# A change to a kernel

A Trainium2 kernel in raw Bass. Each change is traced through the code before it is run; then its result is given, and at the end why.

## The inputs

The reference program's inputs, by name, type and shape:

~~~text
x: float32 [8, 256, 1024]
ctx_4096: float32 [8, 256, 1024]
L0_attn_w_qkv: float32 [1024, 1536]
L0_attn_w_o: float32 [1024, 1024]
L0_xattn_Wq: float32 [1024, 1024]
L0_xattn_bq: float32 [1024]
L0_xattn_Wk: float32 [1024, 1024]
L0_xattn_bk: float32 [1024]
L0_ffn_qweight: int32 [8, 1024, 32]
L0_ffn_lut4: float32 [1024, 16]
L0_ffn_lut8: float32 [1024, 256]
L0_ffn_bias: float32 [1024]
~~~

## The kernel

This version passes the check below. Parts that the changes do not touch are left out, as marked.

~~~python
import itertools
import math
from contextlib import ExitStack
import numpy as np
import concourse.bass as bass
from concourse import mybir
F32, F32R, I32 = mybir.dt.float32, mybir.dt.float32r, mybir.dt.int32
ALU, ACT, AX = mybir.AluOpType, mybir.ActivationFunctionType, mybir.AxisListType
P = 128
BATCH, SEQ, D = 8, 256, 1024
TOK = BATCH * SEQ
TILES = TOK // P
KT = D // P
HEADS, KVH, HD = 32, 8, 32
# ... lines 15 to 28 left out
GROUPS = TOK // GROUP
FULL = GROUPS - 1
# ... lines 31 to 44 left out
def decoder_layer(nc, x, x_cols, ctx_in, ctx_cols, w_qkv, w_o, wq, bq, wk, bk, qweight, lut4, bias, rope, out):
# ... lines 46 to 53 left out
    with top:
# ... lines 55 to 112 left out
        def rot_tile(n, t):
            return (rot if n < PAIRS * FULL else rot_last)[:, n % 2, t, :]
# ... lines 115 to 119 left out
        wo_hi, wo_lo, wo_in = parts(a2, "wo", [P, KT, D])
# ... lines 121 to 179 left out
            sem("att_lo_ready"))
        wo_done, wo_pair, y1_part, y1_stats, y1_mv, y1_var, y1_rstd, y1_ready = (
            sem("wo_done"), sem("wo_pair"), sem("y1_part"), sem("y1_stats"), sem("y1_mv"), sem("y1_var"), sem("y1_rstd"), sem("y1_ready"))
        y1_ld, x1_stored = sems("y1_ld", 2), sems("x1_stored", 2)
        wk_ld, b_ld, wk_hi_ready, wk_lo_ready = sems("wk_ld", 2), sem("b_ld"), sem("wk_hi_ready"), sem("wk_lo_ready")
        bhi_ready, blo_ready, b_part_step, bA_done, bA_ready, b_spread, cD_ready = (
            sem("bhi_ready"), sem("blo_ready"), sem("b_part_step"), sem("bA_done"), sem("bA_ready"),
            sem("b_spread"), sem("cD_ready"))
        m_done, m_hi_ready, m_lo_ready, u_done, urow_ready, ubc_ready = (
            sem("m_done"), sem("m_hi_ready"), sem("m_lo_ready"), sem("u_done"), sem("urow_ready"), sem("ubc_ready"))
        ctx_ld, x1_ld = sem("ctx_ld"), sems("x1_ld", GT)
        cx_hi_ready, cx_lo_ready = sem("cx_hi_ready"), sem("cx_lo_ready")
        cT_ld, cT_hi_ready, cT_lo_ready, cT_lo2_ready = (
            sem("cT_ld"), sem("cT_hi_ready"), sem("cT_lo_ready"), sem("cT_lo2_ready"))
        x1ps_ready, x1ps_free, x1T_hi_ready = sem("x1ps_ready"), sem("x1ps_free"), sem("x1T_hi_ready")
        acc_done, acc_free, k_hi_ready = sem("acc_done"), sem("acc_free"), sem("k_hi_ready")
        cu_ready, cu_free, s_ready, d_ready, p2T_hi_ready = (
            sem("cu_ready"), sem("cu_free"), sem("s_ready"), sem("d_ready"), sem("p2T_hi_ready"))
        s2_main, s2_done, nmax2_raw, nmax2_ready, exp2_done, rinv2_ready, p2T_done, p2T_ready = (
            sem("s2_main"), sem("s2_done"), sem("nmax2_raw"), sem("nmax2_ready"), sem("exp2_done"), sem("rinv2_ready"),
            sem("p2T_done"), sem("p2T_ready"))
        y2_stats, y2_mv, y2_var, y2_rstd, y2_ready, x2_stored = (
            sem("y2_stats"), sem("y2_mv"), sem("y2_var"), sem("y2_rstd"), sem("y2_ready"), sems("x2_stored", GT))
        f_ld, bias_ld, x2_ld = sem("f_ld"), sem("bias_ld"), sems("x2_ld", 2)
        x2ps_ready, x2T_hi_ready, x2T_lo_ready, x2b_ready, ffn_done = (
            sem("x2ps_ready"), sem("x2T_hi_ready"), sem("x2T_lo_ready"), sem("x2b_ready"), sem("ffn_done"))
        y3_part, y3_stats, y3_mv, y3_var, y3_rstd, y3_ready, out_stored = (
            sem("y3_part"), sem("y3_stats"), sem("y3_mv"), sem("y3_var"), sem("y3_rstd"), sem("y3_ready"),
            sems("out_stored", 2))
        PAIR_BANK = ((bank[0], bank[1]), (bank[2], bank[3]))
        VBANK = (bank[4], bank[5])
        FBANK = (bank[6], bank[7])
        ORDER = [(g, c) for g in range(FULL) for c in range(PAIRS + 1)]
        PARTS_OF = {(g, c): ((1, 1, 0, 1, 1, 1), (1, 2, 1, 1, 1, 1), (1, 2, 1, 1, 1, 2))[g][c] for g, c in ORDER}
        PART_END = dict(zip(ORDER, itertools.accumulate(PARTS_OF[at] for at in ORDER)))
        DECODED_AT = {b: next(i for i, at in enumerate(ORDER) if PART_END[at] >= 4 * b + 4) for b in range(EARLY)}
        SPREAD_AT = {b: next(i for i, at in enumerate(ORDER) if PART_END[at] >= 4 * b + 1) for b in range(EARLY)}
        F_TURN = {ORDER[i + 2]: b for b, i in DECODED_AT.items() if i + 2 < len(ORDER)}
        LUT_LOAD = {ORDER[i]: b + 1 for b, i in DECODED_AT.items()}
        PLANES_LOAD = {ORDER[i + 1]: b + 1 for b, i in SPREAD_AT.items()}
        SUB = 3 * KVH
        LAG = 3
        PV_LAG = LAG + 2
        OUT_LAG = PV_LAG + 0
        SBANK = (bank[0], bank[1], bank[2])
        TBANK = (bank[3], bank[4])
        OBANK = bank[5]
        WBANK = (bank[6], bank[7])
# ... lines 228 to 243 stand in the diff
            return (0, 1) if pos == 0 else (2, 3) if pos == 1 else (0, 1, 2, 3)
        def probT_used(b, k):
            return 2 * (KVH * b + k // 3) - (2 if k % 3 == 0 else 1)
        def keys_of(pos):
            return 2 * P if pos < 2 else P
        X1PS, ACC, SPS = (bank[2], bank[3]), (bank[4], bank[5]), (bank[6], bank[7])
        def key_use(it):
            return it - 1 if it else ACC_USES - 3
        def att_use(t, half, last):
            return KT - 1 + 2 * t + half + (1 if t == GT - 1 and not last else 0)
        def use_of(g, i):
            return ACC_USES * g + i + 1
        def acc_bank(a, i):
            return ACC[use_of(a, i) % 2]
        X2PS, YPS = (bank[2], bank[3]), ((bank[0], bank[1]), (bank[4], bank[5]))
        block = top.enter_context(nc.Block())
        def wait(eng, s, value):
            if not (isinstance(value, int) and value <= 0):
                eng.wait_ge(s, value)
        def wait_alone(eng, s, value):
            wait(eng, s, value)
            eng.nop(nofuse=True)
        @block.sync
        def _(sp):
            def load_x(g, kt):
                if g:
                    sp.wait_ge(x_used, KT * (g - 1) + kt + 1)
                sp.dma_start(x_in[:, kt, :], x_cols[g * KT + kt, :, :]).then_inc(xw_ld[kt], 16)
            def load_planes(b):
                sp.dma_start(planes[:, :, :], qweight[0:BITS, bass.ds(b * P, P), :].rearrange("q o w -> o q w"))\
                  .then_inc(planes_ld, 16)
            def load_lut(b):
                sp.dma_start(lut[:, :], lut4[bass.ds(b * P, P), :]).then_inc(lut_ld, 16)
            for kt in range(KT):
                sp.dma_start(w_in[:, 0, kt, :], w_qkv[:, 0, kt, :]).then_inc(xw_ld[kt], 16)
                load_x(0, kt)
            for c in range(1, PAIRS + 1):
                sp.dma_start(w_in[:, c, :, :], w_qkv[:, c, :, :]).then_inc(w_ld[c - 1], 16)
                if c == 1:
                    sp.dma_start(tab[:, :, :], rope[:, :, :]).then_inc(tab_ld, 16)
                    load_planes(0)
                    load_lut(0)
            for i, v in enumerate((bq, bk)):
                with nc.allow_non_contiguous_dma(reason="two short vectors, once"):
                    sp.dma_start(b_raw[:, i, :], v.rearrange("(t p) -> p t", p=P)).then_inc(b_ld, 16)
            def store_pair(g, c):
                store_rows(PAIRS * g + c, c, slice(g * GROUP, (g + 1) * GROUP))
            def store_item(i):
                _, c, e = ITEMS[i]
                store_rows(item_pair(i), c, slice(FULL * GROUP + e * SEQ, FULL * GROUP + (e + 1) * SEQ))
# ... lines 294 to 308 left out
            def decode_loads(at):
                if at in F_TURN:
                    store_f(F_TURN[at])
                if at in PLANES_LOAD:
                    sp.wait_ge(codes_ready, 2 * PLANES_LOAD[at])
                    load_planes(PLANES_LOAD[at])
                if at in LUT_LOAD:
                    sp.wait_ge(pick_step, PICKS * LUT_LOAD[at])
                    load_lut(LUT_LOAD[at])
# ... lines 318 to 330 left out
            for g in range(FULL):
# ... lines 332 to 334 left out
                for kt in range(KT):
                    load_x(g + 1, kt)
                decode_loads((g, PAIRS - 2))
                store_pair(g, PAIRS - 2)
                decode_loads((g, PAIRS - 1))
                for j in range(2):
                    store_v(g, j)
                if g < FULL - 1:
                    decode_loads((g, PAIRS))
                store_pair(g, PAIRS - 1)
                if g == 0:
                    sp.wait_ge(r_stored[0], 64 * 3)
                    sp.wait_ge(r_stored[1], 64 * 2)
                    sp.wait_ge(v_stored, 32)
                    for unit in range(3):
                        load_unit(0, unit, False)
            decode_loads((FULL - 1, PAIRS))
            store_v(FULL, 0)
            store_v(FULL, 1)
            def load_wo(kts):
                for kt in kts:
                    sp.dma_start(wo_in[:, kt, :], w_o[kt * P:(kt + 1) * P, :]).then_inc(wo_ld, 16)
            def load_wq(dts):
                for dt in dts:
                    sp.dma_start(wq_in[:, dt, :], wq[dt * P:(dt + 1) * P, :]).then_inc(wq_ld, 16)
            def load_y1(b, st):
                if not isinstance(b, int) or b:
                    sp.wait_ge(x1_stored[st], 16 * b)
                sp.dma_start(y1[:, st, :], xt[bass.ds(b * SEQ + st * P, P), :]).then_inc(y1_ld[st], 16)
            def store_x1(b, st):
                sp.wait_ge(y1_ready, 2 * b + st + 1)
                sp.dma_start(x1_scr[bass.ds(b * SEQ + st * P, P), :], y1[:, st, :]).then_inc(x1_stored[st], 16)
            sp.wait_ge(fps_ready, 2 * EARLY)
            load_unit(0, 3, False)
            store_f(EARLY - 1)
            load_wo((2, 3))
            load_unit(0, 4)
            store_item(2)
            store_item(3)
            load_unit(0, 5)
            store_item(4)
            sp.wait_ge(b_done, item_pair(5) + 1)
            load_wo((4, 5))
            load_unit(0, 6)
            store_item(5)
            load_wo((6, 7))
            store_item(6)
            sp.wait_ge(b_done, item_pair(7) + 1)
# ... lines 383 to 397 stand in the diff
                    load_wq(range(4, KT))
                    for slot in range(2):
                        sp.wait_ge(r_stored[slot], 64 * ((LAST_PAIRS + 1 - slot) // 2))
                    sp.wait_ge(v_stored, 32 * GROUPS)
                    for st in range(2):
                        load_y1(0, st)
                if age >= 2:
                    store_x1(b - 2, 1)
                load_unit(b, 4)
                if age >= 2:
                    load_y1(b - 1, 1)
                for unit in range(5, KVH):
                    load_unit(b, unit)
                store_x1(b - 1, 0)
                if not last:
                    load_unit(b + 1, 0)
                load_y1(b, 0)
                if not last:
                    load_unit(b + 1, 1)
            stage2_batch(1, 1, False)
            with sp.Fori(2, BATCH - 1) as b:
                stage2_batch(b, 2, False)
            stage2_batch(BATCH - 1, 2, True)
            def load_wk(m):
                if m >= 2:
                    sp.wait_ge(u_done, m - 1)
                    sp.wait_ge(m_done, 2 * (m - 1))
                sp.dma_start(wk_in[:, m % 2, :, :], wk[:, m * P:(m + 1) * P].rearrange("(t p) c -> p t c", p=P))\
                  .then_inc(wk_ld[m % 2], 16)
            def load_ctx(g):
                for t in range(GT):
                    sp.dma_start(cx_in[:, t, :], cx[bass.ds(g * GROUP + t * P, P), :]).then_inc(ctx_ld, 16)
            def load_cols(g, dst):
                for kt in range(KT):
                    sp.dma_start(dst[:, kt, :], ctx_cols[bass.ds(g * KT + kt, 1), :, :].rearrange("o p s -> p (o s)"))\
                      .then_inc(cT_ld, 16)
            def load_x1(g, t):
                if not isinstance(g, int) or g:
                    sp.wait_ge(x2_stored[t], 16 * g)
                sp.dma_start(x1_st[:, t, :], x1_scr[bass.ds(g * GROUP + t * P, P), :]).then_inc(x1_ld[t], 16)
            def store_x2(g, t):
                sp.wait_ge(y2_ready, GT * g + t + 1)
                sp.dma_start(x2_scr[bass.ds(g * GROUP + t * P, P), :], x1_st[:, t, :]).then_inc(x2_stored[t], 16)
            sp.wait_ge(pv_done, 2 * KVH * BATCH)
            load_wk(0)
            load_wk(1)
            load_cols(0, cT_first)
            store_x1(BATCH - 2, 1)
# ... lines 446 to 510 left out
        def _(pe):
# ... lines 512 to 516 left out
                for h in range(2):
                    for i in range(4):
                        kt = 4 * h + i
                        mm = nc.tensor.transpose(banks[h][:, i * P:(i + 1) * P], src[:, kt * P:(kt + 1) * P], ident[:, :])
                    mm.then_inc(ready, 1)
            def turn_f(b, banks=FBANK):
                pe.wait_ge(pick_step, PICKS * b + PICKS)
                wait(pe, f_lo_ready, 2 * b)
                turn(decode_tiles(b)[1][:, :].bitcast(F32), banks, fps_ready)
            def qk_pair(g, c):
                n = PAIRS * g + c
                wait(pe, r_ready, n - 1)
                for kt in range(KT):
                    if g == 0 and c == 0:
                        pe.wait_ge(w_lo_ready, kt + 1)
                    if g == 0 and c == 1 and kt % 4 == 0:
                        pe.wait_ge(w_lo_ready, KT + kt // 4 + 1)
                    if g == 0 and c > 1 and kt % 4 == 0:
                        pe.wait_ge(w_lo2_ready, 2 * (c - 2) + kt // 4 + 1)
                    if c == 0:
                        pe.wait_ge(x_lo_ready, KT * g + kt + 1)
                    for half in range(2):
                        cols = slice(half * P, (half + 1) * P)
                        mm = product(PAIR_BANK[n % 2][half][:, :], w_hi[:, c, kt, cols], w_lo[:, c, kt, cols],
                                     x_hi[:, kt, :], x_lo[:, kt, :], kt == 0, kt == KT - 1)
                        if kt == KT - 1:
                            mm.then_inc((a_done, b_done)[half], 1)
            def values(g):
                wait(pe, v_copied, 2 * g)
                for kt in range(KT):
                    if g == 0 and kt % 4 == 0:
                        pe.wait_ge(w_lo2_ready, 2 * (PAIRS - 2) + kt // 4 + 1)
                    for t in range(GT):
                        o = VBANK[t // 2][:, t % 2 * KCOLS:(t % 2 + 1) * KCOLS]
                        toks = slice(t * P, (t + 1) * P)
                        for ps in range(3):
                            mm = nc.tensor.matmul(o, (x_lo if ps == 2 else x_hi)[:, kt, toks],
                                                  (w_lo if ps == 1 else w_hi)[:, PAIRS, kt, :],
                                                  start=kt == 0 and ps == 0 and t % 2 == 0,
                                                  stop=kt == KT - 1 and ps == 2 and t % 2 == 1, skip_group_check=True)
                    mm.then_inc(x_used, 1)
            for at in ORDER:
                if at[1] < PAIRS:
                    qk_pair(*at)
                else:
                    values(at[0])
                if at == (0, 0):
                    pe.wait_ge(consts_step, 4)
# ... lines 565 to 571 stand in the diff
                    o = WBANK[i % 2][:, side * SEQ:(side + 1) * SEQ]
                    if i == 0 and m == 0:
                        pe.wait_ge(f_lo_ready, 2 * (EARLY - 1))
                    if i == 0 and m % 6 == 0:
                        pe.wait_ge(x_lo_ready, KT * FULL + kt + 1)
                    if i in (2, 3) and m == 0:
                        pe.wait_ge(v_copied, 2 * FULL + i - 1)
                    if i > 3 and m == 0:
                        pe.wait_ge(r_ready, item_pair(i - 2) + 1)
                    if what == "values":
                        t = 2 * e + side
                        mm = nc.tensor.matmul(o, (x_lo if ps == 2 else x_hi)[:, kt, t * P:(t + 1) * P],
                                              (w_lo if ps == 1 else w_hi)[:, PAIRS, kt, :], start=m == 0, stop=m == ITEM_MMS - 1,
                                              skip_group_check=True)
                    else:
                        mm = nc.tensor.matmul(o, (w_lo if ps == 2 else w_hi)[:, c, kt, side * P:(side + 1) * P],
                                              (x_lo if ps == 1 else x_hi)[:, kt, e * SEQ:(e + 1) * SEQ], start=m == 0,
                                              stop=m == ITEM_MMS - 1, skip_group_check=True)
                    if m == ITEM_MMS - 1:
                        mm.then_inc(x_used if what == "values" else b_done, 1)
            def turn_last(h):
                pe.wait_ge(pick_step, PICKS * EARLY)
                pe.wait_ge(f_lo_ready, 2 * (EARLY - 1) + h)
                src = decode_tiles(EARLY - 1)[1][:, :].bitcast(F32)
                for i in range(4):
                    mm = nc.tensor.transpose(OBANK[:, i * P:(i + 1) * P], src[:, (4 * h + i) * P:(4 * h + i + 1) * P], ident[:, :])
                mm.then_inc(fps_ready, 1)
            def scores(b, k):
                u, pos, unit = SUB * b + k, k % 3, k // 3
                slot, o = unit % SLOTS, SBANK[pos]
                if pos == 0:
                    pe.wait_ge(unit_ld[slot], 7 * 16 * (KVH // SLOTS * b + unit // SLOTS + 1))
                wait(pe, exp_done, u - 2)
                if isinstance(u, int) and u < 3:
                    pe.wait_ge(r_ready, PAIRS * FULL)
                hs, keys = heads_of(pos), keys_of(pos)
                t0 = P if pos < 2 else 0
                for i, h in enumerate(hs):
                    mm = nc.tensor.matmul(o[:, i * keys:(i + 1) * keys], q3[slot][:, h, t0:t0 + P],
                                     k3[slot][:, 0:keys], start=i == 0, stop=i == len(hs) - 1, skip_group_check=True)
                mm.then_inc(s_done, 1)
            def turn_probs(b, k):
                u, pos = SUB * b + k, k % 3
                pe.wait_ge(prob_ready, u + 1)
                if isinstance(u, int) and u < 2:
                    pe.wait_ge(v_copied, 2 * FULL)
                taken(b, k - 2)
                tb = TBANK[k % 2]
                blocks = [(t, i) for t in range(keys_of(pos) // P) for i in range(len(heads_of(pos)))]
                for at, (t, i) in enumerate(blocks):
                    c = i * keys_of(pos) + t * P
                    mm = nc.tensor.transpose(tb[:, at * P:(at + 1) * P], prob[:, k % 4, c:c + P], ident[:, :])
                mm.then_inc(pT_done, 1)
            def taken(b, k):
                if isinstance(b, int) and SUB * b + k < 0:
# ... lines 627 to 676 left out
            def project_step(b, k, age):
                i = k - WO_STEP
                part = WO[len(WO) * (i % SUB) // SUB:len(WO) * (i % SUB + 1) // SUB]
# ... lines 680 to 683 left out
            def stage2_batch(b, age):
                for k in range(SUB):
                    scores(b, k)
                    if age == 0 and TURN_LAST.get(k) == 0:
# ... lines 688 to 690 left out
                    if age == 0 and TURN_LAST.get(k) == 1:
# ... lines 692 to 697 left out
            def late(b, k, what):
                what(b - 1, k + SUB) if k < 0 else what(b, k)
# ... lines 700 to 885 left out
        def _(act):
# ... lines 887 to 905 left out
            def rope_high(n):
                act.wait_ge(r_ready, n + 1)
                copy(rot_tile(n, 1).bitcast(F32R), rot_tile(n, 0))
                copy(rot_tile(n, 3).bitcast(F32R), rot_tile(n, 2)).then_inc(r_hi_ready, 1)
            def values_out(g, j):
                act.wait_ge(x_used, KT * (g + 1) if g < FULL else KT * FULL + j + 1)
                wait(act, v_stored, 16 * (2 * g + j))
                copy(v_st[:, :, :].rearrange("p t c -> p (t c)"), (VBANK if g < FULL else WBANK)[j][:, :]).then_inc(v_copied, 1)
# ... lines 914 to 919 left out
            for g, c in ORDER:
# ... lines 921 to 923 left out
                if c < PAIRS:
                    rope_high(PAIRS * g + c)
                else:
                    for kt in range(4, KT):
                        x_high(g + 1, kt)
                    values_out(g, 0)
                if g == 0 and c < 3:
                    w_high(c + 3)
                if (g, c) in F_TURN:
                    f_high(F_TURN[g, c])
                if c == PAIRS:
                    values_out(g, 1)
            def exponent(b, k):
                u, pos = SUB * b + k, k % 3
                act.wait_ge(nmax_ready, u + 1)
                wait(act, pT_done, u - 3)
                wait(act, rinv_ready, u - 3)
                keys, n = keys_of(pos), len(heads_of(pos))
                for i in range(n):
                    mm = nc.scalar.activation(prob[:, k % 4, i * keys:(i + 1) * keys], SBANK[pos][:, i * keys:(i + 1) * keys],
                                              ACT.Exp, bias=nmax[:, k % 4, i:i + 1], scale=-1.0,
                                              accum_out=rsum[:, k % 4, i:i + 1])
                mm.then_inc(exp_done, 1)
            def probs_out(b, k):
                u, pos = SUB * b + k, k % 3
                if pos == 1:
                    return
                act.wait_ge(pT_done, u + 1)
                wait(act, pv_done, probT_used(b, k))
                copy(probT[:, k % 4, :], TBANK[k % 2][:, :]).then_inc(pT_act, 1)
            def att_high(b, pair):
                if isinstance(b, int) and b == 0 and pair == 0:
                    for slot in range(2):
                        act.wait_ge(r_stored[slot], 64 * ((PAIRS * FULL + 1 - slot) // 2))
                wait(act, att_ready, KVH * b + 2 * pair + 2)
                if pair < 3:
                    wait(act, wo_pair, 3 * b + pair - 2)
                else:
                    wait(act, wo_done, 4 * b)
                copy(att_hi[:, 2 * pair:2 * pair + 2, :].rearrange("p k s -> p (k s)"),
                     att[:, 2 * pair:2 * pair + 2, :].rearrange("p k s -> p (k s)")).then_inc(att_hi_ready, 1)
            def late(b, k, what):
                what(b - 1, k + SUB) if k < 0 else what(b, k)
            def wq_high(dt, half):
                one = lambda w: w[:, bass.ds(dt, 1), half * BANK:(half + 1) * BANK]
                copy(one(wq_hi), one(wq_in)).then_inc(wq_hi_ready, 1)
            def wo_high(kt):
                act.wait_ge(wo_ld, 16 * KT)
# ... lines 972 to 981 stand in the diff
                        exponent(b, k)
                    else:
                        exponent(b, k)
# ... lines 985 to 992 stand in the diff
                        wo_high(WO_STEPS[age, k])
                    if age and k in WQ_HIGH_STEP:
                        act.wait_ge(wq_ld, 16 * KT)
                        wq_high(b - 1, WQ_HIGH_STEP[k])
            stage2_batch(0, 0)
            stage2_batch(1, 1)
            with act.Fori(2, BATCH) as b:
                stage2_batch(b, 2)
            for k in range(SUB - LAG, SUB):
                probs_out(BATCH - 1, k)
            for pair in (2, 3):
                att_high(BATCH - 1, pair)
            for half in range(2):
                wq_high(KT - 1, half)
            act.wait_ge(b_ld, 32)
            copy(b_hl[:, :, :, 0], b_raw[:, :, :]).then_inc(bhi_ready, 1)
            def wk_high(m, slot, uses):
                act.wait_ge(wk_ld[slot], 16 * uses)
                copy(wk_hi[:, slot, :, :], wk_in[:, slot, :, :]).then_inc(wk_hi_ready, 1)
            def m_high(m, slot, half):
                act.wait_ge(m_done, 2 * m + half + 1)
                copy(m_hi[:, bass.ds(m, 1), half * BANK:(half + 1) * BANK],
                     bank[2 * slot + half][:, :].unsqueeze(1)).then_inc(m_hi_ready, 1)
            def u_row(m):
                act.wait_ge(u_done, m + 1)
                copy(b_rows[0:2, 0, bass.ds(m * P, P)], bank[6][0:2, 0:P]).then_inc(urow_ready, 1)
            wk_high(0, 0, 1)
            wk_high(1, 1, 1)
            act.wait_ge(b_spread, 1)
            copy(cD[:, :], OBANK[:, 0:1]).then_inc(cD_ready, 1)
            for m in range(KT - 1):
                if m == KT - 2:
                    act.wait_ge(fps_ready, 2 * (BATCH - 1))
                for half in range(2):
                    m_high(m, m % 2, half)
                if m == 0:
                    u_row(0)
                if m in F_FOLD:
                    f_high(*F_FOLD[m])
                u_row(m + 1)
                if m < KT - 2:
                    wk_high(m + 2, m % 2, m // 2 + 2)
            act.wait_ge(pick_step, PICKS * BATCH)
            for half in range(2):
                act.wait_ge(b_spread, half + 3)
                copy(u_bc[:, half * BANK:(half + 1) * BANK], WBANK[half][:, :]).then_inc(ubc_ready, 1)
            def ctx_high(g, kt, src):
                if kt == 0:
# ... lines 1041 to 1134 left out
        def _(dve):
# ... lines 1136 to 1151 left out
            def rope_pair(n, c, even, odd):
                ty, seqs = 0 if c == PAIRS - 1 else 2, 2 if n < PAIRS * FULL else 1
                if n < PAIRS * FULL:
# ... lines 1155 to 1157 left out
                if n == PAIRS * FULL:
# ... lines 1159 to 1166 left out
                if n < PAIRS * FULL:
# ... lines 1168 to 1173 left out
            def rope_item(i):
                o = WBANK[i % 2]
                rope_pair(item_pair(i), ITEMS[i][1], o[:, 0:SEQ], o[:, SEQ:2 * SEQ])
            def decode(b):
# ... lines 1178 to 1197 left out
                def leaf(o, i, after=0):
                    at = count[0]
                    count[0] += 1
                    def go():
                        if at == 0:
# ... lines 1203 to 1215 left out
                def choose(o, bit, other):
                    at = count[0]
                    count[0] += 1
                    def go():
                        wait_alone(dve, pick_step, PICKS * b + at)
# ... lines 1221 to 1250 left out
            def maxima(b, k):
                u, pos = SUB * b + k, k % 3
# ... lines 1253 to 1260 left out
            def inverse(b, k):
                u, n = SUB * b + k, len(heads_of(k % 3))
# ... lines 1263 to 1265 left out
            def probs_out(b, k):
                u, pos = SUB * b + k, k % 3
                if pos == 1:
                    dve.wait_ge(pT_done, u + 1)
                    wait(dve, pv_done, probT_used(b, k))
                    nc.vector.tensor_copy(probT[:, k % 4, :], TBANK[k % 2][:, :]).then_inc(pT_dve, 1)
            def out_unit(b, k, behind):
                unit = k // 3
                if k % 3 == 2:
                    dve.wait_ge(pv_done, 2 * (KVH * b + unit + 1))
                    if behind:
                        dve.wait_ge(att_hi_ready, 4 * (b - 1) + unit // 2 + 1)
                    nc.vector.tensor_copy(att[:, unit, :], OBANK[:, 0:SEQ]).then_inc(att_ready, 1)
            def att_low(b, pair):
                dve.wait_ge(att_hi_ready, 4 * b + pair + 1)
                flat = lambda w: w[:, 2 * pair:2 * pair + 2, :].rearrange("p k s -> p (k s)")
                low(flat(att_lo), flat(att), flat(att_hi)).then_inc(att_lo_ready, 1)
            def add_part(b, g):
                st, half = g // 2, g % 2
                cols = slice(half * BANK, (half + 1) * BANK)
                dve.wait_ge(wo_done, 4 * b + g + 1)
                if half == 0:
                    dve.wait_ge(y1_ld[st], 16 * b + 16)
                nc.vector.tensor_tensor(y1[:, st, cols], WBANK[g % 2][:, :], y1[:, st, cols], ALU.add).then_inc(y1_part, 1)
                dve.wait_ge(y1_part, 4 * b + g + 1)
                nc.vector.bn_stats(st1[:, st, half, :], y1[:, st, cols]).then_inc(y1_stats, 1)
                if half == 1:
                    wait_alone(dve, y1_stats, 4 * b + g + 1)
                    nc.vector.bn_aggr(mv1[:, st, :], st1[:, st, :, :].rearrange("p h s -> p (h s)")).then_inc(y1_mv, 1)
                    dve.wait_ge(y1_mv, 2 * b + st + 1)
                    nc.vector.tensor_scalar_add(rs1[:, st, 0:1], mv1[:, st, 1:2], EPS).then_inc(y1_var, 1)
            def normalise(b, st):
                dve.wait_ge(y1_rstd, 2 * b + st + 1)
                nc.vector.tensor_scalar(y1[:, st, :], y1[:, st, :], mv1[:, st, 0:1], rs1[:, st, 1:2], ALU.subtract,
                                        ALU.mult).then_inc(y1_ready, 1)
            def late(b, k, what, *more):
                what(b - 1, k + SUB, *more) if k < 0 else what(b, k, *more)
            def stage2_batch(b, age):
                for k in range(SUB):
                    maxima(b, k)
                    if age or k >= 1:
                        late(b, k - 1, inverse)
                    if k in ADD_STEP and ADD_STEP[k][0] <= age:
                        add_part(b - ADD_STEP[k][0], ADD_STEP[k][1])
                    if age or k >= LAG:
                        late(b, k - LAG, probs_out)
                    if k >= OUT_LAG:
                        out_unit(b, k - OUT_LAG, age > 0)
                    elif age:
# ... lines 1315 to 1324 stand in the diff
                        kt = WO_STEPS[age, k - 1]
                        dve.wait_ge(wo_hi_ready, kt + 1)
                        low(wo_lo[:, kt, :], wo_in[:, kt, :], wo_hi[:, kt, :]).then_inc(wo_lo_ready, 1)
                    if k in NORM_STEP and NORM_STEP[k][0] <= age:
                        normalise(b - NORM_STEP[k][0], NORM_STEP[k][1])
            stage2_batch(0, 0)
            stage2_batch(1, 1)
            with dve.Fori(2, BATCH) as b:
                stage2_batch(b, 2)
            inverse(BATCH - 1, SUB - 1)
            for k in range(SUB, SUB + OUT_LAG):
                if k - LAG < SUB:
                    probs_out(BATCH - 1, k - LAG)
                out_unit(BATCH - 1, k - OUT_LAG, True)
            for pair in (1, 2, 3):
                att_low(BATCH - 1, pair)
            add_part(BATCH - 2, 3)
            normalise(BATCH - 2, 1)
            dve.wait_ge(b_ld, 32)
            nc.vector.tensor_tensor(b_prod[:, :], b_raw[:, 0, :], b_raw[:, 1, :], ALU.mult).then_inc(b_part_step, 1)
            dve.wait_ge(bhi_ready, 1)
            low(b_hl[:, :, :, 1], b_raw[:, :, :], b_hl[:, :, :, 0]).then_inc(blo_ready, 1)
            dve.wait_ge(b_part_step, 1)
            nc.vector.tensor_reduce(b_part[:, :], b_prod[:, :], axis=AX.X, op=ALU.add).then_inc(b_part_step, 1)
            def wk_low(m, slot):
                dve.wait_ge(wk_hi_ready, m + 1)
                low(wk_lo[:, slot, :, :], wk_in[:, slot, :, :], wk_hi[:, slot, :, :]).then_inc(wk_lo_ready, 1)
            def m_low(m, slot, half):
                dve.wait_ge(m_hi_ready, 2 * m + half + 1)
                row = lambda w: w[:, bass.ds(m, 1), half * BANK:(half + 1) * BANK]
                low(row(m_lo), bank[2 * slot + half][:, :].unsqueeze(1), row(m_hi)).then_inc(m_lo_ready, 1)
            wk_low(0, 0)
            wk_low(1, 1)
            for g in range(4):
                add_part(BATCH - 1, g)
                if g % 2:
                    normalise(BATCH - 1, g // 2)
            late_steps = [go for b in range(EARLY, BATCH) for part in decode(b) for go in part]
            def decode_late(first, n):
                for go in late_steps[first:first + n]:
                    go()
            decode_late(0, 5)
            m_low(0, 0, 0)
            decode_late(5, 5)
            m_low(0, 0, 1)
            decode_late(10, 5)
            for half, o in enumerate((bank[7], bank[4])):
                dve.wait_ge(bA_done, half + 1)
# ... lines 1373 to 1511 left out
        @block.gpsimd
        def _(pool):
            nc.gpsimd.memset(ident[:, :], 0.0)
            nc.gpsimd.memset(mask[:, :], 0.0)
            nc.gpsimd.memset(ones[:, :], 1.0)
            nc.gpsimd.memset(neg_half[:, :], -0.5).then_inc(consts_step, 1)
            pool.wait_ge(consts_step, 1)
            nc.gpsimd.affine_select(out=ident[:, :], in_=ident[:, :], compare_op=ALU.not_equal, fill=1.0, base=0,
                                    pattern=[[-1, P]], channel_multiplier=1).then_inc(consts_step, 1)
            nc.gpsimd.affine_select(out=mask[:, P:2 * P], in_=mask[:, P:2 * P], compare_op=ALU.is_ge, fill=MASKED, base=0,
                                    pattern=[[-1, P]], channel_multiplier=1).then_inc(consts_step, 1)
            pool.wait_ge(consts_step, 3)
            nc.gpsimd.tensor_copy(ones_r[:, :], ones[:, :]).then_inc(consts_step, 1)
            def w_low(c):
                for h in range(2):
                    pool.wait_ge(w_hi_ready, KT + 2 * (c - 1) + h + 1)
                    flat = lambda w: w[:, c, 4 * h:4 * h + 4, :].rearrange("p k s -> p (k s)")
                    nc.gpsimd.tensor_tensor(flat(w_lo), flat(w_in), flat(w_hi).bitcast(F32), ALU.subtract)\
                        .then_inc(w_lo2_ready, 1)
            def rope_low(n):
                tile = lambda t: rot_tile(n, t)
                pool.wait_ge(r_hi_ready, n + 1)
                if n + 1 < PAIRS * FULL:
                    pool.wait_ge(a_turned, n + 2)
                nc.gpsimd.tensor_tensor(tile(0), tile(0), tile(1), ALU.subtract)
                nc.gpsimd.tensor_tensor(tile(2), tile(2), tile(3), ALU.subtract).then_inc(r_lo_ready, 1)
            w_low(2)
            w_low(3)
            for g, c in ORDER:
                if c < PAIRS:
                    rope_low(PAIRS * g + c)
                if g == 0 and c < 2:
                    w_low(c + 4)
            def rstd1(b, st):
                pool.wait_ge(y1_var, 2 * b + st + 1)
                nc.gpsimd.tensor_tensor(rs1[:, st, 1:2], rs1[:, st, 0:1], neg_half[:, :], ALU.pow).then_inc(y1_rstd, 1)
            def scale_probs(b, k):
                u, pos = SUB * b + k, k % 3
                n, keys = len(heads_of(pos)), keys_of(pos)
                pool.wait_ge(rinv_ready, u + 1)
                pr = prob[:, k % 4, :].rearrange("p (h t) -> p h t", t=keys)
                nc.gpsimd.tensor_tensor(pr, pr, rinv[:, k % 4, 0:n].unsqueeze(2).to_broadcast([P, n, keys]), ALU.mult)\
                    .then_inc(prob_ready, 1)
            def wq_low(dt, half):
                one = lambda w: w[:, bass.ds(dt, 1), half * BANK:(half + 1) * BANK]
                pool.wait_ge(wq_hi_ready, 2 * dt + half + 1)
                nc.gpsimd.tensor_tensor(one(wq_lo), one(wq_in), one(wq_hi).bitcast(F32), ALU.subtract).then_inc(wq_lo_ready, 1)
            def stage2_batch(b, age):
                for k in range(SUB):
# ... lines 1561 to 1570 stand in the diff
            stage2_batch(1, 1)
            with pool.Fori(2, BATCH) as b:
                stage2_batch(b, 2)
            for half in range(2):
                wq_low(KT - 1, half)
            rstd1(BATCH - 2, 1)
            for st in range(2):
                rstd1(BATCH - 1, st)
            def context_by_u(g, a):
                pool.wait_ge(ctx_ld, 16 * GT * (g + 1))
                for t in range(GT):
                    if t:
                        natural_low(g, t - 1)
                    pool.wait_ge(cu_free, GT * g + t + 1)
                    nc.gpsimd.tensor_tensor(cu[:, :], cx_in[:, t, :], u_bc[:, :], ALU.mult).then_inc(cu_ready, 1)
            def ctx_low(g, kt, src):
                pool.wait_ge(cT_hi_ready, KT * g + kt + 1)
                nc.gpsimd.tensor_tensor(cT_lo[:, kt, :], src[:, kt, :], cT_hi[:, kt, :].bitcast(F32), ALU.subtract)\
                    .then_inc(cT_lo2_ready, 1)
            def natural_low(g, t):
                pool.wait_ge(cx_hi_ready, GT * g + t + 1)
                pool.wait_ge(cu_ready, GT * g + t + 1)
                nc.gpsimd.tensor_tensor(cx_lo[:, t, :], cx_in[:, t, :], cx_hi[:, t, :].bitcast(F32), ALU.subtract)\
                    .then_inc(cx_lo_ready, 1)
            def cross_group(g, a, last):
                context_by_u(g, a)
                natural_low(g, GT - 1)
                for t in range(GT):
                    if not last:
                        for kt in ((0, 1, 2), (3, 4, 5, 6, 7), (), ())[t]:
                            ctx_low(g + 1, kt, cT_in)
                    pool.wait_ge(y2_var, GT * g + t + 1)
                    nc.gpsimd.tensor_tensor(rv2[:, t, 1:2], rv2[:, t, 0:1], neg_half[:, :], ALU.pow).then_inc(y2_rstd, 1)
                    pool.wait_ge(y2_rstd, 2 * (GT * g + t) + 1)
                    nc.gpsimd.tensor_scalar(rv2[:, t, 2:3], mv2[:, t, 0:1], rv2[:, t, 1:2], -1.0, ALU.mult, ALU.mult)\
                        .then_inc(y2_rstd, 1)
            pool.wait_ge(ubc_ready, 2)
            pool.wait_ge(f_stored, 32 * BATCH)
            with pool.Fori(0, GROUPS // 2 - 1) as g2:
                cross_group(2 * g2, 0, False)
                cross_group(2 * g2 + 1, 1, False)
            cross_group(GROUPS - 2, 0, False)
            cross_group(GROUPS - 1, 1, True)
            pool.wait_ge(bias_ld, 16)
            with pool.Fori(0, BATCH) as b:
                for j in range(2):
                    n = 2 * b + j
                    pool.wait_ge(x2_ld[j], 16 * b + 16)
                    nc.gpsimd.tensor_tensor(x2b[:, j, :], x2_st[:, j, :], bias_bc[:, :], ALU.add).then_inc(x2b_ready, 1)
# ... lines 1620 to 1639 left out
~~~

## The check

Each version is built for the chip and then run in the instruction-level simulator with its race detector on. The run must end, and the outputs must be finite and agree with the reference within bounds. A version can fail by a data race, a semaphore race, a deadlock, NaN or inf, wrong values, a read of memory that it has not written, or a refusal by the build. The simulator fills memory that was never written with NaN and refuses most reads of bytes that still belong to an earlier tile. The race detector takes semaphore waits and drains, with what follows from them, as order. Queue order serves between TensorE's matmuls and transposes, except in the row-tile case below; on another engine it does not order a compute instruction's write after an earlier compute instruction's read, whatever the distance. It also counts as data races, when nothing orders them, two engines on one PSUM bank and 32-partition quadrant, reads included; two matmuls from different row tiles of one tiling mode into one bank and quadrant; and two Pool instructions in which different Q7 cores both read or both write the same 16 partitions, the cores being counted from each operand's start partition. A wait on an engine's compute instruction covers its earlier compute instructions. Most reads of SBUF or PSUM bytes last written under another tensor's name are refused, padding included.

## Change 1, to the kernel above

~~~diff
--- before.py
+++ after.py
@@ -228,16 +228,18 @@
         ITEMS = [("values", 0, j) for j in range(2)] + [("pair", c, e) for c in (0, 1, 4, 2, 3) for e in range(2)]
         ITEM_MMS = 6 * KT
         LAST_PAIRS = PAIRS * FULL + len(ITEMS) - 2
+        FILL_STEPS = 20
+        ITEM_DONE = {-(-(i + 1) * FILL_STEPS // len(ITEMS)): i for i in range(len(ITEMS))}
         def item_pair(i):
             return PAIRS * FULL + i - 2
-        TURN_LAST = {4: 0, 5: 1}
+        TURN_LAST = {3: 0, 4: 1}
         WO_STEP = 2
         ADD_STEP = {12: (1, 0), 14: (1, 1), 20: (1, 2), 2: (2, 3)}
         RSTD_STEP = {14: (1, 0), 2: (2, 1)}
         NORM_STEP = {16: (1, 0), 4: (2, 1)}
         SPLIT_STEP = {22: (0, 0), 23: (0, 1), 1: (1, 2), 5: (1, 3)}
         LOW_STEP = {23: (0, 0), 0: (1, 1), 2: (1, 2), 6: (1, 3)}
-        WO_STEPS = {(0, 18): 0, (0, 19): 1, (0, 20): 2, (0, 21): 3, (1, 1): 4, (1, 2): 5, (1, 3): 6, (1, 4): 7}
+        WO_STEPS = {(0, 16): 0, (0, 17): 1, (0, 18): 2, (0, 19): 3, (0, 21): 4, (0, 22): 5, (0, 23): 6, (1, 0): 7}
         WQ_HIGH_STEP, WQ_LOW_STEP = {9: 0, 12: 1}, {10: 0, 13: 1}
         F_FOLD = {1: (BATCH - 3, (bank[7], bank[4])), 4: (BATCH - 2, (bank[7], bank[4])), KT - 1: (BATCH - 1, (bank[0], bank[1]))}
         def heads_of(pos):
@@ -383,15 +385,15 @@
             load_unit(0, 7)
             load_wo((0, 1))
             store_item(7)
+            store_item(8)
             load_unit(1, 0)
-            store_item(8)
             store_item(9)
+            store_item(10)
             load_unit(1, 1)
-            store_item(10)
+            store_item(11)
             def stage2_batch(b, age, last):
                 load_unit(b, 2)
                 if age == 1:
-                    store_item(11)
                     load_wq(range(4))
                 load_unit(b, 3)
                 if age == 1:
@@ -565,7 +567,9 @@
                 if at in F_TURN:
                     turn_f(F_TURN[at])
             def fill(k):
-                for at in range(len(ITEMS) * ITEM_MMS * k // SUB, len(ITEMS) * ITEM_MMS * (k + 1) // SUB):
+                if k >= FILL_STEPS:
+                    return
+                for at in range(len(ITEMS) * ITEM_MMS * k // FILL_STEPS, len(ITEMS) * ITEM_MMS * (k + 1) // FILL_STEPS):
                     i, m = at // ITEM_MMS, at % ITEM_MMS
                     what, c, e = ITEMS[i]
                     kt, side, ps = m // 6, m // 3 % 2, m % 3
@@ -972,10 +976,8 @@
                 copy(wo_hi[:, kt, :], wo_in[:, kt, :]).then_inc(wo_hi_ready, 1)
             def stage2_batch(b, age):
                 for k in range(SUB):
-                    if age == 0 and k >= 7 and k % 2 == 1:
-                        rope_high(item_pair((k - 3) // 2))
-                    if age == 1 and k == 1:
-                        rope_high(item_pair(11))
+                    if age == 0 and ITEM_DONE.get(k - 1, 0) > 1:
+                        rope_high(item_pair(ITEM_DONE[k - 1]))
                     if age == 0:
                         if k >= LAG:
                             probs_out(b, k - LAG)
@@ -985,8 +987,8 @@
                         late(b, k - LAG, probs_out)
                     if k in SPLIT_STEP and SPLIT_STEP[k][0] <= age:
                         att_high(b - SPLIT_STEP[k][0], SPLIT_STEP[k][1])
-                    if age == 0 and k in (2, 4):
-                        values_out(FULL, k // 4)
+                    if age == 0 and ITEM_DONE.get(k, 2) < 2:
+                        values_out(FULL, ITEM_DONE[k])
                     if age == 0 and k in TURN_LAST:
                         f_high(EARLY - 1, (OBANK, OBANK), (TURN_LAST[k],))
                     if age < 2 and (age, k) in WO_STEPS:
@@ -1315,10 +1317,8 @@
                         out_unit(b - 1, k - OUT_LAG + SUB, False)
                     if k in LOW_STEP and LOW_STEP[k][0] <= age:
                         att_low(b - LOW_STEP[k][0], LOW_STEP[k][1])
-                    if age == 0 and k >= 6 and k % 2 == 0:
-                        rope_item((k - 2) // 2)
-                    if age == 1 and k == 0:
-                        rope_item(11)
+                    if age == 0 and ITEM_DONE.get(k, 0) > 1:
+                        rope_item(ITEM_DONE[k])
                     if age == 0 and k in TURN_LAST:
                         f_low(EARLY - 1, (OBANK, OBANK), (TURN_LAST[k],))
                     if age < 2 and (age, k - 1) in WO_STEPS:
@@ -1561,10 +1561,8 @@
                     if k in RSTD_STEP and RSTD_STEP[k][0] <= age:
                         rstd1(b - RSTD_STEP[k][0], RSTD_STEP[k][1])
                     scale_probs(b, k)
-                    if age == 0 and k >= 7 and k % 2 == 1:
-                        rope_low(item_pair((k - 3) // 2))
-                    if age == 1 and k == 1:
-                        rope_low(item_pair(11))
+                    if age == 0 and ITEM_DONE.get(k - 1, 0) > 1:
+                        rope_low(item_pair(ITEM_DONE[k - 1]))
                     if age and k in WQ_LOW_STEP:
                         wq_low(b - 1, WQ_LOW_STEP[k])
             stage2_batch(0, 0)
~~~

### Trace

1. The hunks in order.
 - Tables: `FILL_STEPS = 20` and `ITEM_DONE` are new. `TURN_LAST` becomes {3: 0, 4: 1}. `WO_STEPS` moves kt 0..7 to (0,16), (0,17), (0,18), (0,19), (0,21), (0,22), (0,23), (1,0).
 - SP: `store_item(8)` and `store_item(10)` each move ahead of one load, and `store_item(11)` leaves `stage2_batch(1, 1, False)`. The stores read `rot_last`.
 - PE `fill`: 576 matmuls into `WBANK` over 20 steps; semaphores `x_used`, `b_done`.
 - ACT: `rope_high` and `values_out` follow `ITEM_DONE`.
 - DVE: `rope_item` follows `ITEM_DONE`.
 - Pool: `rope_low` follows `ITEM_DONE`.

2. `ITEM_DONE` is ceil((i+1)*20/12). With 12 items this gives {2:0, 4:1, 5:2, 7:3, 9:4, 10:5, 12:6, 14:7, 15:8, 17:9, 19:10, 20:11}. The keys are distinct, so no item is lost. The consumers at key+1 run at steps 6, 8, 10, 11, 13, 15, 16, 18, 20 and 21, all below SUB = 24.

3. Fill trips: `576 * k // 20` gives 0, 28, 57, 86, 115, 144, 172, 201 and so on up to 576 at k = 20.
 - Item 0 ends at matmul 47, in fill(1); item 1 ends at 95, in fill(3); item 2 ends at 143, in fill(4); item 11 ends at 575, in fill(19).
 - Each key is therefore the step after the item's last fill. The early return for k >= 20 drops nothing.

4. Can the fill waits form a cycle?
 - Item 2 starts in fill(3) and waits `v_copied` at 2*FULL+1, from ACT step 2. Item 3 starts in fill(5) and needs ACT step 4. `values_out` for item 0 sits at k = 2, after fill(1), and for item 1 at k = 4, after fill(3).
 - Item 4 starts at matmul 192, in fill(6), and waits `r_ready` for item 2. DVE `rope_item(2)` is at step 5, whose `maxima(b, 5)` follows scores of step 5, already issued.
 - At the end, item 11 starts at 528, in fill(18), and needs item 9, roped at DVE step 17. No printed wait runs forward in step number.

5. Do the SP stores hold up a load that PE needs? `load_unit(0, 7)`, used at step 21, still comes before `store_item(7)`. `store_item(8)` needs Pool step 16 and `store_item(11)` Pool step 21. All four precede loads of batch 1 units 0 to 2, which PE first needs at steps 24, 27 and 30. The body of `load_unit` is left out; the printed order shows no cycle.

6. `turn_last` moves to steps 3 and 4 and writes `OBANK`. ACT's `f_high` and DVE's `f_low` use the same table, so those consumers move along. The PE lines between `TURN_LAST.get(k) == 0` and `== 1` are left out. The first `out_unit` copy out of `OBANK` belongs to k = 2, which DVE reaches at step 7. Nothing printed puts attention output into `OBANK` before the turn is finished.

7. Is `wo_high(0)` at step 16 too early for bytes that PE may still read? `exponent(b, 16)` stands before it in that step. It waits for `nmax_ready`, which follows scores of step 16, which come after fill(15) on PE.
 - fill(15) ends at 460, so items 0 to 8 are complete. In the old schedule step 18 followed 432 matmuls, items 0 to 8 as well.
 - kt 1 at step 17 follows 489 matmuls against 456 before; kt 2 at 18 follows 518 against 480; kt 3 at 19 follows 547 against 504. kt 4 at 21 comes after all the items.
 - `wo_high` also waits `wo_ld` at 16*KT. The last of these loads, `load_wo((0, 1))`, follows `b_done` for item 7 (fill(13)) and `store_item(6)`, both earlier. This closes for the PE reads.

8. `WBANK` when projection takes over: `WO_STEP = 2`, so the first projection step is batch 1, k = 2, after `scores(1, 2)` if the order in the left-out body is the usual one. `wait(pe, exp_done, u - 2)` with u = 26 asks for 24. That needs exponent 23, hence DVE `maxima(0, 23)`, which follows `rope_item(11)` at DVE step 20. The last bank read is covered.

9. The low half of `wo`. DVE tests `if age < 2 and (age, k - 1) in WO_STEPS:` inside `for k in range(SUB):`. By hand:
 - age 0, k = 17, 18, 19, 20 give kt 0, 1, 2, 3.
 - age 0, k = 22 and 23 give kt 4 and 5.
 - Key (0, 23) would need k = 24 at age 0, and k stops at 23.
 - age 1, k = 0 looks up (1, -1), which is not a key.
 - age 1, k = 1 looks up (1, 0) and gives kt 7.
 
 So kt 6 is skipped. In the old table the keys ended at (0,21) and (1,4), so no key stood on the last step of a batch and all eight came out.

10. Does another line write `wo_lo[:, 6, :]`? The printed writer is `low(wo_lo[:, kt, :], wo_in[:, kt, :], wo_hi[:, kt, :]).then_inc(wo_lo_ready, 1)`. After `stage2_batch(1, 1)` DVE runs only age 2, where `age < 2` is false. ACT does write `wo_hi` for kt 6 at (0,23), since its lookup is (age, k); `wo_hi_ready` reaches 8. `wo_lo_ready` stops at 7.

11. What does PE meet? The projection's operands and its wait on `wo_lo_ready` are in left-out lines.
 - If it waits kt+1 before each kt, kt 6 asks for 7. The increment of kt 7 supplies that number, so the wait passes and the matmul reads a slice never written as `wo_lo`. The simulator refuses it. A later wait for 8 would never be met, but the read comes first.
 - If it waits per pair or for all eight at once, it asks for 8 and PE hangs before the read.
 
 Either way the projection cannot be right.

12. Weighing: spacing of items, banks and stores hold as printed. The certain fault is the missing low split of kt 6, on every schedule. Whether it appears as a refused read or a hang turns on an unseen wait. The increments come one per kt, and `qk_pair` waits kt by kt where its increments come that way. The forecast is a read of an unwritten `wo_lo` slice, with a deadlock on `wo_lo_ready` as the close second.

Verdict before the run: it reads memory that it has not written, or goes out of bounds (chance of passing: 3 in 100).

### Result

The version read memory that it had not written, or went out of bounds.

~~~text
RuntimeError: Attempt to read data for sbuf tensor wo_lo (id: 60) accessed memory that's potentially conflicting with
  - wo_in (line 62, 
~~~

## Trying a fix

Step 9 of the trace found this fault, and step 11 its symptom: the slice of `wo_lo` for kt 6 still holds `wo_in` bytes, the conflict named before the message is cut. The DVE lookup must carry key (0, 23) into batch 1, k = 0, keeping the new table.

~~~diff
--- before.py
+++ after.py
@@ -1322,6 +1322,7 @@
                     if age == 0 and k in TURN_LAST:
                         f_low(EARLY - 1, (OBANK, OBANK), (TURN_LAST[k],))
-                    if age < 2 and (age, k - 1) in WO_STEPS:
-                        kt = WO_STEPS[age, k - 1]
+                    wo_at = (age, k - 1) if k else (age - 1, SUB - 1)
+                    if age < 2 and wo_at in WO_STEPS:
+                        kt = WO_STEPS[wo_at]
                         dve.wait_ge(wo_hi_ready, kt + 1)
                         low(wo_lo[:, kt, :], wo_in[:, kt, :], wo_hi[:, kt, :]).then_inc(wo_lo_ready, 1)
~~~

DVE now splits kt 6 at batch 1, k = 0, after ACT's `wo_high(6)` at (0, 23), and kt 7 at k = 1, so `wo_lo_ready` reaches 8 in kt order. Age 0, k = 0 looks up (-1, 23), which is no key, and age 2 stays excluded. The added wait points backward in step number. The remaining risk is a race from the denser fill or the earlier turns in left-out lines, which the refused read may have hidden. Chance of passing: 85 in 100.

The patched version passed the check.

The run confirms that serving key (0, 23) at batch 1, k = 0 cures the fault. It was not run on a chip. Nothing of the change is given up. "must carry key (0, 23)" into batch 1 is too strong even with the new table kept: a DVE lookup by `(age, k)` would also serve every key, since `dve.wait_ge(wo_hi_ready, kt + 1)` already orders the low split after ACT's `wo_high` (not run). The message names `wo_in` but no slice; kt 6 follows from the printed lookup. That projection starts at k = 2 rests on left-out lines.

## Why change 1 failed

The rule comes from the code: a table read one step late, as `(age, k - 1)` inside `for k in range(SUB):`, serves an entry only if the next step lies in the same batch. Before the change no key stood on a batch's last step, and this alone protected the lookup.

A chip would be harmed (not run): by the code nothing computes that low part, so the projection would take raw weights or leftover bytes for it, or hang on a wait for the eighth increment.

The trace in hindsight. The forecast was right. Steps 9 and 10 decided it, and both hold. One sentence of step 5 is false: the four stores do not all precede the loads of batch 1 units 0 to 2. Only `store_item(8)` stands before `load_unit(1, 0)`; items 9 and 10 are stored after it, and item 11 after `load_unit(1, 1)`. The verdict did not rest on it.

Step 11 rested on the left-out projection waits. The result settles its doubt: PE reached the read, so a wait for 8 did not stop it first. Whether a later wait for 8 would hang remains open.

Step 7 assumed where `fill` is called, step 8 the order of scores and projection, and steps 5 and 6 left-out bodies. The patched version keeps those schedules, so the check accepted them.

To carry over. When a step table is retimed, list every reader of it with its own offset, such as `(age, k)` and `(age, k - 1)`, and run each one over the first and last step of a batch to confirm that every entry is served.
